# Attention masks rebuilt as 64-wide factored blocks, with the set-up work moved to earlier steps

A Trainium2 kernel in Tile, reviewed for correctness before it was run.

## The reference

~~~python
import numpy as np
import jax
import jax.numpy as jnp
def _softmax(x, axis=-1):
    return jax.nn.softmax(x, axis=axis)
def _gelu(x):
    return jax.nn.gelu(x, approximate=True)
def _silu(x):
    return jax.nn.silu(x)
def _sigmoid(x):
    return jax.nn.sigmoid(x)
def _layernorm(x, axis=-1, eps=1e-05):
    m = jnp.mean(x, axis=axis, keepdims=True)
    v = jnp.var(x, axis=axis, keepdims=True)
    return (x - m) / jnp.sqrt(v + eps)
def _scatter_add(tgt, idx, src, axis=0):
    return tgt.at[idx].add(src)
def _segment_sum(src, seg, n):
    return jax.ops.segment_sum(src, seg, n)
kernel_name = 'mk_sandwich_d1_jaxref_r8_993c89'
def setup_inputs(seed: int=0):
    np.random.seed(seed)
    _w = jnp.asarray
    def _L0_attn_setup():
        import jax, jax.numpy as jnp
        import numpy as np
        B, S, SE, H, NH = (1, 256, 256, 128, 16)
        HD = H // NH
        INNER = 4 * H
        EPS = 1e-05
        def layer_norm(x, g, b):
            mu = jnp.mean(x, axis=-1, keepdims=True)
            var = jnp.mean(jnp.square(x - mu), axis=-1, keepdims=True)
            return (x - mu) * jax.lax.rsqrt(var + EPS) * g + b
        def split_heads(x):
            b, t, _ = x.shape
            return x.reshape(b, t, NH, HD).transpose(0, 2, 1, 3)
        def merge_heads(x):
            b, nh, t, hd = x.shape
            return x.transpose(0, 2, 1, 3).reshape(b, t, nh * hd)
        def _attn_core(q, k, v, extra_bias=None, causal_bool=False, tril_diag2_additive=False):
            w = jnp.einsum('bhqd,bhkd->bhqk', q, k) / jnp.sqrt(jnp.asarray(HD, q.dtype))
            ql, kl = (q.shape[-2], k.shape[-2])
            neg = jnp.finfo(w.dtype).min
            if causal_bool:
                mask = jnp.tril(jnp.ones((ql, kl), bool))
                w = jnp.where(mask[None, None], w, neg)
            if tril_diag2_additive:
                cm = jnp.tril(jnp.ones((ql, kl), w.dtype), k=2)
                w = w + jnp.where(cm == 0, neg, jnp.zeros((), w.dtype))[None, None]
            if extra_bias is not None:
                w = w + extra_bias[:, None, None, :]
            w = jax.nn.softmax(w, axis=-1)
            return jnp.einsum('bhqk,bhkd->bhqd', w, v)
        key = jax.random.key(seed)
        ks = jax.random.split(key, 16)
        n = lambda k, shp: jax.random.normal(k, shp, jnp.float32) * 0.02
        return {'hidden_states': jax.random.normal(ks[0], (B, S, H), jnp.float32), 'encoder_hidden_states': jax.random.normal(ks[1], (B, SE, H), jnp.float32), 'scorer_logits': jax.random.normal(ks[2], (B, SE), jnp.float32), 'ln1_g': jnp.ones((H,), jnp.float32), 'ln1_b': jnp.zeros((H,), jnp.float32), 'c_attn_w': n(ks[3], (H, 3 * H)), 'c_attn_b': jnp.zeros((3 * H,), jnp.float32), 'attn_proj_w': n(ks[4], (H, H)), 'attn_proj_b': jnp.zeros((H,), jnp.float32), 'lnx_g': jnp.ones((H,), jnp.float32), 'lnx_b': jnp.zeros((H,), jnp.float32), 'q_attn_w': n(ks[5], (H, H)), 'q_attn_b': jnp.zeros((H,), jnp.float32), 'x_kv_w': n(ks[6], (H, 2 * H)), 'x_kv_b': jnp.zeros((2 * H,), jnp.float32), 'x_proj_w': n(ks[7], (H, H)), 'x_proj_b': jnp.zeros((H,), jnp.float32), 'ln2_g': jnp.ones((H,), jnp.float32), 'ln2_b': jnp.zeros((H,), jnp.float32), 'fc_w': n(ks[8], (H, INNER)), 'fc_b': jnp.zeros((INNER,), jnp.float32), 'mlp_proj_w': n(ks[9], (INNER, H)), 'mlp_proj_b': jnp.zeros((H,), jnp.float32)}
    _L0_attn_in = _L0_attn_setup()
    def _L0_ffn_setup():
        import jax, jax.numpy as jnp
        import numpy as np
        D_MODEL = 128
        FFN = 128
        N_EXPERTS = 8
        N_SHARED = 1
        TOP_K = 2
        B, S = (2, 256)
        def _swiglu(h):
            a, b = jnp.split(h, 2, axis=-1)
            return jax.nn.silu(a) * b
        key = jax.random.key(seed)
        ks = jax.random.split(key, 12)
        sc = 0.02
        return {'x': jax.random.normal(ks[0], (B, S, D_MODEL), dtype=jnp.float32), 'gate_w': jax.random.normal(ks[1], (D_MODEL, N_EXPERTS), dtype=jnp.float32) * sc, 'gate_b': jnp.zeros((N_EXPERTS,), dtype=jnp.float32), 'sw1': jax.random.normal(ks[2], (N_SHARED, D_MODEL, 2 * FFN), dtype=jnp.float32) * sc, 'sb1': jnp.zeros((N_SHARED, 2 * FFN), dtype=jnp.float32), 'sw2': jax.random.normal(ks[3], (N_SHARED, FFN, D_MODEL), dtype=jnp.float32) * sc, 'sb2': jnp.zeros((N_SHARED, D_MODEL), dtype=jnp.float32), 'rw1': jax.random.normal(ks[4], (N_EXPERTS, D_MODEL, 2 * FFN), dtype=jnp.float32) * sc, 'rb1': jnp.zeros((N_EXPERTS, 2 * FFN), dtype=jnp.float32), 'rw2': jax.random.normal(ks[5], (N_EXPERTS, FFN, D_MODEL), dtype=jnp.float32) * sc, 'rb2': jnp.zeros((N_EXPERTS, D_MODEL), dtype=jnp.float32)}
    _L0_ffn_in = _L0_ffn_setup()
    _d = {'L0_attn_hidden_states': _L0_attn_in['hidden_states'], 'L0_attn_encoder_hidden_states': _L0_attn_in['encoder_hidden_states'], 'L0_attn_scorer_logits': _L0_attn_in['scorer_logits'], 'L0_attn_ln1_g': _L0_attn_in['ln1_g'], 'L0_attn_ln1_b': _L0_attn_in['ln1_b'], 'L0_attn_c_attn_w': _L0_attn_in['c_attn_w'], 'L0_attn_c_attn_b': _L0_attn_in['c_attn_b'], 'L0_attn_attn_proj_w': _L0_attn_in['attn_proj_w'], 'L0_attn_attn_proj_b': _L0_attn_in['attn_proj_b'], 'L0_attn_lnx_g': _L0_attn_in['lnx_g'], 'L0_attn_lnx_b': _L0_attn_in['lnx_b'], 'L0_attn_q_attn_w': _L0_attn_in['q_attn_w'], 'L0_attn_q_attn_b': _L0_attn_in['q_attn_b'], 'L0_attn_x_kv_w': _L0_attn_in['x_kv_w'], 'L0_attn_x_kv_b': _L0_attn_in['x_kv_b'], 'L0_attn_x_proj_w': _L0_attn_in['x_proj_w'], 'L0_attn_x_proj_b': _L0_attn_in['x_proj_b'], 'L0_attn_ln2_g': _L0_attn_in['ln2_g'], 'L0_attn_ln2_b': _L0_attn_in['ln2_b'], 'L0_attn_fc_w': _L0_attn_in['fc_w'], 'L0_attn_fc_b': _L0_attn_in['fc_b'], 'L0_attn_mlp_proj_w': _L0_attn_in['mlp_proj_w'], 'L0_attn_mlp_proj_b': _L0_attn_in['mlp_proj_b'], 'L0_ffn_gate_w': _L0_ffn_in['gate_w'], 'L0_ffn_gate_b': _L0_ffn_in['gate_b'], 'L0_ffn_sw1': _L0_ffn_in['sw1'], 'L0_ffn_sb1': _L0_ffn_in['sb1'], 'L0_ffn_sw2': _L0_ffn_in['sw2'], 'L0_ffn_sb2': _L0_ffn_in['sb2'], 'L0_ffn_rw1': _L0_ffn_in['rw1'], 'L0_ffn_rb1': _L0_ffn_in['rb1'], 'L0_ffn_rw2': _L0_ffn_in['rw2'], 'L0_ffn_rb2': _L0_ffn_in['rb2']}
    _x0 = _d['L0_attn_hidden_states']
    _d['L0_attn_hidden_states'] = jax.random.normal(jax.random.fold_in(jax.random.key(seed), 1), (32, 256, 128), dtype=_x0.dtype)
    del _x0
    return _d
def reference(L0_attn_hidden_states, L0_attn_encoder_hidden_states, L0_attn_scorer_logits, L0_attn_ln1_g, L0_attn_ln1_b, L0_attn_c_attn_w, L0_attn_c_attn_b, L0_attn_attn_proj_w, L0_attn_attn_proj_b, L0_attn_lnx_g, L0_attn_lnx_b, L0_attn_q_attn_w, L0_attn_q_attn_b, L0_attn_x_kv_w, L0_attn_x_kv_b, L0_attn_x_proj_w, L0_attn_x_proj_b, L0_attn_ln2_g, L0_attn_ln2_b, L0_attn_fc_w, L0_attn_fc_b, L0_attn_mlp_proj_w, L0_attn_mlp_proj_b, L0_ffn_gate_w, L0_ffn_gate_b, L0_ffn_sw1, L0_ffn_sb1, L0_ffn_sw2, L0_ffn_sb2, L0_ffn_rw1, L0_ffn_rb1, L0_ffn_rw2, L0_ffn_rb2):
    def _L0_attn_ref(hidden_states, encoder_hidden_states, scorer_logits, ln1_g, ln1_b, c_attn_w, c_attn_b, attn_proj_w, attn_proj_b, lnx_g, lnx_b, q_attn_w, q_attn_b, x_kv_w, x_kv_b, x_proj_w, x_proj_b, ln2_g, ln2_b, fc_w, fc_b, mlp_proj_w, mlp_proj_b):
        import jax, jax.numpy as jnp
        import numpy as np
        B, S, SE, H, NH = (1, 256, 256, 128, 16)
        HD = H // NH
        INNER = 4 * H
        EPS = 1e-05
        def layer_norm(x, g, b):
            mu = jnp.mean(x, axis=-1, keepdims=True)
            var = jnp.mean(jnp.square(x - mu), axis=-1, keepdims=True)
            return (x - mu) * jax.lax.rsqrt(var + EPS) * g + b
        def split_heads(x):
            b, t, _ = x.shape
            return x.reshape(b, t, NH, HD).transpose(0, 2, 1, 3)
        def merge_heads(x):
            b, nh, t, hd = x.shape
            return x.transpose(0, 2, 1, 3).reshape(b, t, nh * hd)
        def _attn_core(q, k, v, extra_bias=None, causal_bool=False, tril_diag2_additive=False):
            w = jnp.einsum('bhqd,bhkd->bhqk', q, k) / jnp.sqrt(jnp.asarray(HD, q.dtype))
            ql, kl = (q.shape[-2], k.shape[-2])
            neg = jnp.finfo(w.dtype).min
            if causal_bool:
                mask = jnp.tril(jnp.ones((ql, kl), bool))
                w = jnp.where(mask[None, None], w, neg)
            if tril_diag2_additive:
                cm = jnp.tril(jnp.ones((ql, kl), w.dtype), k=2)
                w = w + jnp.where(cm == 0, neg, jnp.zeros((), w.dtype))[None, None]
            if extra_bias is not None:
                w = w + extra_bias[:, None, None, :]
            w = jax.nn.softmax(w, axis=-1)
            return jnp.einsum('bhqk,bhkd->bhqd', w, v)
        residual = hidden_states
        x = layer_norm(hidden_states, ln1_g, ln1_b)
        qkv = x @ c_attn_w + c_attn_b
        q, k, v = jnp.split(qkv, 3, axis=-1)
        a = _attn_core(split_heads(q), split_heads(k), split_heads(v), causal_bool=True)
        a = merge_heads(a) @ attn_proj_w + attn_proj_b
        hidden_states = a + residual
        residual = hidden_states
        x = layer_norm(hidden_states, lnx_g, lnx_b)
        q = x @ q_attn_w + q_attn_b
        kv = encoder_hidden_states @ x_kv_w + x_kv_b
        k, v = jnp.split(kv, 2, axis=-1)
        a = _attn_core(split_heads(q), split_heads(k), split_heads(v), extra_bias=scorer_logits, tril_diag2_additive=True)
        a = merge_heads(a) @ x_proj_w + x_proj_b
        hidden_states = residual + a
        residual = hidden_states
        x = layer_norm(hidden_states, ln2_g, ln2_b)
        h = jax.nn.gelu(x @ fc_w + fc_b, approximate=True)
        hidden_states = residual + (h @ mlp_proj_w + mlp_proj_b)
        return hidden_states
    def _L0_ffn_ref(x, gate_w, gate_b, sw1, sb1, sw2, sb2, rw1, rb1, rw2, rb2):
        import jax, jax.numpy as jnp
        import numpy as np
        D_MODEL = 128
        FFN = 128
        N_EXPERTS = 8
        N_SHARED = 1
        TOP_K = 2
        B, S = (2, 256)
        def _swiglu(h):
            a, b = jnp.split(h, 2, axis=-1)
            return jax.nn.silu(a) * b
        hs = jnp.einsum('bsd,ndf->nbsf', x, sw1) + sb1[:, None, None, :]
        shared_out = jnp.einsum('nbsf,nfd->bsd', _swiglu(hs), sw2) + sb2.sum(0)
        probs = jax.nn.softmax(x @ gate_w + gate_b, axis=-1)
        topk_probs, topk_idx = jax.lax.top_k(probs, TOP_K)
        cw = jnp.sum(jax.nn.one_hot(topk_idx, N_EXPERTS, dtype=x.dtype) * topk_probs[..., None], axis=2)
        hr = jnp.einsum('bsd,edf->ebsf', x, rw1) + rb1[:, None, None, :]
        out_e = jnp.einsum('ebsf,efd->ebsd', _swiglu(hr), rw2) + rb2[:, None, None, :]
        routed_out = jnp.einsum('ebsd,bse->bsd', out_e, cw)
        return shared_out + routed_out
    x = L0_attn_hidden_states
    x = x + _layernorm(_L0_attn_ref(_layernorm(x, axis=-1), L0_attn_encoder_hidden_states, L0_attn_scorer_logits, L0_attn_ln1_g, L0_attn_ln1_b, L0_attn_c_attn_w, L0_attn_c_attn_b, L0_attn_attn_proj_w, L0_attn_attn_proj_b, L0_attn_lnx_g, L0_attn_lnx_b, L0_attn_q_attn_w, L0_attn_q_attn_b, L0_attn_x_kv_w, L0_attn_x_kv_b, L0_attn_x_proj_w, L0_attn_x_proj_b, L0_attn_ln2_g, L0_attn_ln2_b, L0_attn_fc_w, L0_attn_fc_b, L0_attn_mlp_proj_w, L0_attn_mlp_proj_b), axis=-1)
    x = x + _layernorm(_L0_ffn_ref(_layernorm(x, axis=-1), L0_ffn_gate_w, L0_ffn_gate_b, L0_ffn_sw1, L0_ffn_sb1, L0_ffn_sw2, L0_ffn_sb2, L0_ffn_rw1, L0_ffn_rb1, L0_ffn_rw2, L0_ffn_rb2), axis=-1)
    return x
_drawn_inputs = setup_inputs
def setup_inputs(seed=0):
    import zlib
    import numpy as np
    out = dict(_drawn_inputs(seed))
    spreads = {'L0_attn_ln1_g': (1.0, 0.6),
     'L0_attn_ln1_b': (0.0, 0.8),
     'L0_attn_c_attn_b': (0.0, 0.55),
     'L0_attn_attn_proj_b': (0.0, 0.1),
     'L0_attn_lnx_g': (1.0, 0.6),
     'L0_attn_lnx_b': (0.0, 0.8),
     'L0_attn_q_attn_b': (0.0, 0.8),
     'L0_attn_x_kv_b': (0.0, 0.583),
     'L0_attn_x_proj_b': (0.0, 0.1),
     'L0_attn_ln2_g': (1.0, 0.6),
     'L0_attn_ln2_b': (0.0, 2.0),
     'L0_attn_fc_b': (0.0, 0.569),
     'L0_attn_mlp_proj_b': (0.0, 0.276),
     'L0_ffn_gate_b': (0.0, 0.1),
     'L0_ffn_sb1': (0.0, 1.95),
     'L0_ffn_sb2': (0.0, 0.1),
     'L0_ffn_rb1': (0.0, 0.8),
     'L0_ffn_rb2': (0.0, 0.632)}
    factors = {'L0_attn_encoder_hidden_states': 8.0,
     'L0_attn_scorer_logits': 8.0,
     'L0_attn_c_attn_w': 8.0,
     'L0_attn_attn_proj_w': 3.602,
     'L0_attn_q_attn_w': 8.0,
     'L0_attn_x_kv_w': 8.0,
     'L0_attn_x_proj_w': 4.316,
     'L0_ffn_rw1': 8.0,
     'L0_ffn_rw2': 8.0,
     'L0_ffn_sw1': 4.766}
    for name, (base, spread) in spreads.items():
        noise = np.random.default_rng([zlib.crc32(name.encode()), seed]).standard_normal(out[name].shape)
        drawn = base * np.exp(spread * noise) if base else spread * noise
        out[name] = jnp.asarray(drawn.astype(out[name].dtype))
    for name, factor in factors.items():
        out[name] = (out[name] * factor).astype(out[name].dtype)
    return out
~~~

## The kernel before

This version passed the check below.

Parts that the change does not touch are left out, as marked.

~~~python
from contextlib import ExitStack
import concourse.bass as bass
import concourse.tile as tile
from concourse import mybir
from concourse._compat import with_exitstack
from concourse.masks import make_identity
F32 = mybir.dt.float32
BF16 = mybir.dt.bfloat16
AF = mybir.ActivationFunctionType
ALU = mybir.AluOpType
AX = mybir.AxisListType
PSUM = bass.MemoryType.PSUM
P = 128
D = 128
S = 256
NH = 16
HD = 8
NG = 4
NJ = 4
FF = 512
NE = 8
EPS = 1e-5
SCALE = HD ** -0.5
NEG = -1e30
LAG = 13
V_BUFS = 4
QK_BUFS = 4
AHEAD = 7
COLS = ["ln1_g", "ln1_b", "lnx_g", "lnx_b", "ln2_g", "ln2_b", "bq", "bk", "bqx", "bkx", "bv", "bvx"]
C_FC = len(COLS)
C_B1 = C_FC + FF // P
NCOL = C_B1 + 2 * (NE + 1)
R_BO, R_BOX, R_BM, R_SC = 0, D, 2 * D, 3 * D
R_GB = R_SC + S
NROW = R_GB + NE
@with_exitstack
def transformer_moe_kernel(ctx: ExitStack, tc: tile.TileContext, ins, out: bass.AP):
    nc = tc.nc
    x_in = ins["x"]
    NT = x_in.shape[0] // P
    NB = NT // 2
    const = ctx.enter_context(tc.tile_pool(name="const", bufs=1))
    h_all = const.tile([P, NT, D], F32, name="h_all")
    xv = x_in.rearrange("(n p) d -> p n d", p=P)
    cols = const.tile([P, NCOL], F32, name="cols")
    nc.scalar.dma_start(out=cols, in_=ins["cols"])
    rows = const.tile([P, NROW], F32, name="rows")
    def weight(name, shape, src, eng):
        t = const.tile(shape, F32, name=name)
# ... lines 50 to 60 left out
    c_of = {n: col(i) for i, n in enumerate(COLS)}
    def row(at, n):
        return rows[:, at : at + n]
    ident = const.tile([P, P], F32, name="ident")
    make_identity(nc, ident)
    ident_b = const.tile([P, P], BF16, name="ident_b")
    make_identity(nc, ident_b)
    nhalf = const.tile([P, 4], F32, name="nhalf")
    nc.gpsimd.memset(nhalf, -0.5)
    strips = const.tile([P, 9 * P + 2 * 32], BF16, name="strips")
    eyes = strips[:, 0 : 9 * P].rearrange("p (a n) -> p a n", n=P)
    eye = eyes[:, 0:4, :]
    eye_q = {False: eye, True: eyes[:, 4:9, :]}
    tri_q, tri_k = strips[:, 9 * P : 9 * P + 32], strips[:, 9 * P + 32 : 9 * P + 64]
    q_spare = {cross: const.tile([HD, S], BF16, name=f"q_spare{int(cross)}") for cross in (False, True)}
    k_spare = const.tile([HD, 3, S], BF16, name="k_spare")
    parts = const.tile([1, 3, S], BF16, name="parts")
    mod32 = const.tile([P, 3 * NJ], F32, name="mod32")
    div32 = const.tile([P, 4], F32, name="div32")
    pick = const.tile([P, NJ, P], BF16, name="pick")
    def spares():
        for cross, t in q_spare.items():
            nc.gpsimd.memset(t, 0.0)
            nc.gpsimd.affine_select(out=t, in_=t, compare_op=ALU.is_ge, fill=NEG, base=2 * cross,
                                    pattern=[[1, S]], channel_multiplier=-32)
        nc.gpsimd.memset(q_spare[True][0:1], 1.0)
        nc.gpsimd.memset(k_spare, 0.0)
        first = k_spare[:, 0, :]
        nc.gpsimd.memset(first, 1.0)
        nc.gpsimd.affine_select(out=first, in_=first, compare_op=ALU.is_ge, fill=0.0, base=0,
                                pattern=[[1, S]], channel_multiplier=-32)
        nc.gpsimd.affine_select(out=first, in_=first, compare_op=ALU.is_ge, fill=0.0, base=31,
                                pattern=[[-1, S]], channel_multiplier=32)
    def diagonals():
        nc.gpsimd.memset(strips[0:32], 0.0)
        for t, n, base in ((eye, 4, 0), (eye_q[True], 5, -2)):
            nc.gpsimd.affine_select(out=t[0:32], in_=t[0:32], compare_op=ALU.not_equal, fill=1.0, base=base,
                                    pattern=[[32, n], [-1, P]], channel_multiplier=1)
        for t, m in ((tri_q, 1), (tri_k, -1)):
            nc.gpsimd.affine_select(out=t[0:32], in_=t[0:32], compare_op=ALU.is_ge, fill=NEG, base=0,
                                    pattern=[[-m, 32]], channel_multiplier=m)
        for g in range(1, NG):
            nc.sync.dma_start(out=strips[32 * g : 32 * g + 32], in_=strips[0:32])
    def logit_parts():
        left = const.tile([1, S], F32, name="left")
        nc.vector.tensor_scalar(left, rows[0:1, R_SC : R_SC + S], -3e38, None, ALU.max)
        for i in range(3):
            nc.vector.tensor_copy(parts[:, i, :], left)
            if i < 2:
                nc.vector.tensor_tensor(left, left, parts[:, i, :], ALU.subtract)
    def picks():
# ... lines 112 to 114 left out
        pick_j = const.tile([P, NJ], F32, name="pick_j")
        nc.vector.tensor_reduce(pick_j, mod32.rearrange("p (t j) -> p j t", j=NJ), AX.X, ALU.add)
        nc.vector.tensor_copy(pick, pick_j.unsqueeze(2).to_broadcast([P, NJ, P]))
    bqs = const.tile([P, 2], F32, name="bqs")
    nc.vector.tensor_scalar(bqs[:, 0:1], c_of["bq"], SCALE, None, ALU.mult)
    nc.vector.tensor_scalar(bqs[:, 1:2], c_of["bqx"], SCALE, None, ALU.mult)
    ps = ctx.enter_context(tc.tile_pool(name="ps", bufs=8, space=PSUM))
    def bank(name):
        return ps.tile([P, 512], F32, tag="ps", name=name)
    out_bias = {cross: const.tile([P, 1, D], F32, name=f"out_bias{int(cross)}") for cross in (False, True)}
    def out_biases():
        for cross, name, w, at in ((False, "bv", wo, R_BO), (True, "bvx", wox, R_BOX)):
            wide = const.tile([P, P], F32, name=f"{name}_wide")
            nc.vector.tensor_copy(wide, c_of[name].to_broadcast([P, P]))
            pb = bank("pb")
            nc.tensor.matmul(pb[:, 0:D], lhsT=wide, rhs=w, start=True, stop=True)
            nc.vector.tensor_tensor(out_bias[cross][:, 0, :], pb[:, 0:D], row(at, D), ALU.add)
    def moments(pool, srcs, tag):
        n = len(srcs)
        st = pool.tile([P, n, 6], F32, tag=f"st{tag}", name="st")
        mv = pool.tile([P, n, 2], F32, tag=f"mv{tag}", name="mv")
        for i, s in enumerate(srcs):
            nc.vector.bn_stats(st[:, i, :], s)
            nc.vector.bn_aggr(mv[:, i, :], st[:, i, :])
        return mv
    def rsqrt(pool, mv, mul, add, tag):
        n = mv.shape[1]
        r = pool.tile([P, n], F32, tag=f"r{tag}", name="r")
# ... lines 143 to 147 left out
    with ExitStack() as actx:
        wk = actx.enter_context(tc.tile_pool(name="wk", bufs=3))
        wl = actx.enter_context(tc.tile_pool(name="wl", bufs=5))
        wtp = actx.enter_context(tc.tile_pool(name="wtp", bufs=1))
        kx = actx.enter_context(tc.tile_pool(name="kx", bufs=1))
        dram = actx.enter_context(tc.tile_pool(name="dram", bufs=1, space=bass.MemoryType.DRAM))
        def transposed(srcs, g, b, dst):
# ... lines 155 to 158 left out
            if g is None:
                nc.scalar.copy(dst, pt[:, 0:n])
            else:
                nc.scalar.activation(dst, pt[:, 0:n], AF.Identity, bias=b, scale=g)
        def query_rows(name):
            return dram.tile([NJ, 32, 4, S], BF16, name=name)
        def key_rows(name):
            return dram.tile([NJ, 32, 4, 3, S], BF16, name=name)
        q_rows = {cross: [query_rows(f"q{int(cross)}{i}") for i in range(QK_BUFS)] for cross in (False, True)}
        k_rows = [key_rows(f"k{i}") for i in range(QK_BUFS)]
        kx_rows = key_rows("kx")
        def fill_spare(d, src):
            n = len(src.shape) - 1
            if n == 1:
                to = d.rearrange("c (g d) i t -> d (c g) i t", d=HD)[:, :, 3, :]
                nc.sync.dma_start(out=to, in_=src.unsqueeze(1).to_broadcast([HD, NJ * NG, S]))
            else:
                to = d.rearrange("c (g d) i j t -> d (c g) i (j t)", d=HD)[:, :, 3, :]
                nc.sync.dma_start(out=to, in_=src.rearrange("d j t -> d (j t)").unsqueeze(1).to_broadcast([HD, NJ * NG, 3 * S]))
        def projected(*todo):
            n = len(todo)
            pq = bank("pq")
            for i, (w, xT, _, _, _) in enumerate(todo):
                nc.tensor.matmul(pq[:, i * S : i * S + S], lhsT=w, rhs=xT, start=True, stop=True)
            x = wk.tile([P, n, S], F32, tag="qk", name="qk", bufs=2)
            for i, (_, _, bias, scale, _) in enumerate(todo):
                nc.scalar.activation(x[:, i, :], pq[:, i * S : i * S + S], AF.Identity, bias=bias, scale=scale)
            p = wk.tile([P, n, 3, S], BF16, tag="qkp", name="qkp", bufs=2)
# ... lines 187 to 189 left out
            nc.gpsimd.tensor_tensor(p[:, :, 2, :], x, p[:, :, 1, :], ALU.subtract)
            for i, (_, _, _, _, d) in enumerate(todo):
                if len(d.shape) == 4:
                    nc.sync.dma_start(out=d.rearrange("c m i t -> (c m) i t")[:, 0:3, :], in_=p[:, i])
                else:
                    nc.sync.dma_start(
                        out=d.rearrange("c m i j t -> (c m) i (j t)")[:, 0:3, :],
                        in_=p[:, i].rearrange("p j t -> p (j t)").unsqueeze(1).to_broadcast([P, 3, 3 * S]))
        def load_queries(t, d):
            nc.sync.dma_start(out=t, in_=d.rearrange("c m i t -> (m i) c t"))
        def load_keys(t, d):
            nc.sync.dma_start(out=t.rearrange("p c j t -> p c (j t)"), in_=d.rearrange("c m i j t -> (m i) c (j t)"))
        qs = {cross: [kx.tile([P, NJ, S], BF16, name=f"qs{int(cross)}{i}") for i in range(QK_BUFS)]
              for cross in (False, True)}
        krs = [kx.tile([P, NJ, 3, S], BF16, name=f"kr{i}") for i in range(QK_BUFS)]
        krx = kx.tile([P, NJ, 3, S], BF16, name="krx")
        WINDOW = (0, 32, 82, 114)
        VW = 164
        def of_heads(t, n):
            return t.rearrange("p s (j x) -> p s j x", x=41)[:, :, :, 0:n]
        def values(w, xT, dst):
            pv = bank("pv")
            for t in range(2):
                nc.tensor.matmul(pv[:, t * D : (t + 1) * D], lhsT=xT[:, t * P : (t + 1) * P], rhs=w,
                                 start=True, stop=True)
            for t in range(2):
                nc.scalar.copy(of_heads(dst[:, t], HD),
                               pv[:, t * D : (t + 1) * D].rearrange("p (s j d) -> p s j d", j=NJ, d=HD))
        v_pads = [kx.tile([P, 2, NG, VW], F32, name=f"vpad{i}") for i in range(V_BUFS)]
        v_cross = kx.tile([P, 2, NG, VW], F32, name="vpadx")
        def value_frame(t):
            nc.vector.memset(t, 0.0)
            for kb in range(2):
                nc.vector.memset(of_heads(t[:, kb], HD + 1)[:, :, :, HD : HD + 1], 1.0)
        mps = {}
        for cross in (False, True):
            for qb in range(2):
                for i in range(2):
                    mps[cross, qb, i] = kx.tile([P, NG, 32], BF16, name=f"mparts{int(cross)}{qb}{i}")
        def max_frames(cross):
            for qb in range(2):
                for i in range(2):
                    nc.gpsimd.memset(mps[cross, qb, i], 0.0)
        encT = kx.tile([P, S], F32, name="encT")
        def encoder_rows():
            fill_spare(kx_rows, k_spare)
            to = kx_rows.rearrange("c (g d) i j t -> d (c g) i (j t)", d=HD)[0:1, :, 3, :]
            nc.sync.dma_start(out=to, in_=parts.rearrange("d j t -> d (j t)").unsqueeze(1).to_broadcast([1, NJ * NG, 3 * S]))
        def encoder_turned():
            transposed([enc[:, 0, :], enc[:, 1, :]], None, None, encT)
        def encoder_keys():
            projected((wkvx[:, 0:D], encT, c_of["bkx"], 1.0, kx_rows))
            load_keys(krx, kx_rows)
        def encoder_values():
            value_frame(v_cross)
            values(wkvx[:, D : 2 * D], encT, v_cross)
        held = {}
        def take(key, x):
            assert key not in held, key
            held[key] = x
        def give(key, x):
            assert held.pop(key) is x
        class Attention:
            def __init__(self, b, cross):
                self.b, self.cross = b, cross
                self.hs = [h_all[:, 2 * b + t, :] for t in range(2)]
                self.ms, self.mp, self.wts, self.avs, self.done = {}, {}, {}, {}, 0
            def load(self):
                self.x = wl.tile([P, 2, D], F32, tag="x", name="x")
                nc.sync.dma_start(out=self.x, in_=xv[:, 2 * self.b : 2 * self.b + 2, :])
            def spares(self):
                i = self.b % QK_BUFS
                fill_spare(q_rows[self.cross][i], q_spare[self.cross])
                if not self.cross:
                    fill_spare(k_rows[i], k_spare)
            def stats(self):
                srcs = self.hs if self.cross else [self.x[:, t, :] for t in range(2)]
                self.mv = moments(wk, srcs, "a")
                if self.cross:
                    self.r = rsqrt(wk, self.mv, 1.0, EPS, "a")
                else:
                    self.r = rsqrt(wk, self.mv, 1.0 + EPS, EPS * EPS, "b")
                    self.r1 = rsqrt(wk, self.mv, 1.0, EPS, "a")
            def normed_in(self):
                self.xn = wk.tile([P, 2, D], F32, tag="xn", name="xn")
                for t in range(2):
                    normed(self.xn[:, t, :], self.hs[t] if self.cross else self.x[:, t, :], self.mv, self.r, t)
            def normed_rows(self):
                for t in range(2):
                    normed(self.hs[t], self.x[:, t, :], self.mv, self.r1, t)
            def biased(self):
                h = h_all[:, 2 * self.b : 2 * self.b + 2, :]
                nc.gpsimd.tensor_tensor(h, h, out_bias[self.cross].to_broadcast([P, 2, D]), ALU.add)
            def turned(self):
                self.xT = wk.tile([P, S], F32, tag="xT", name="xT")
                n = "lnx" if self.cross else "ln1"
                transposed([self.xn[:, 0, :], self.xn[:, 1, :]], c_of[n + "_g"], c_of[n + "_b"], self.xT)
            def projections(self):
# ... lines 288 to 291 left out
                if self.cross:
                    projected((wqx, self.xT, bqs[:, 1:2], SCALE, dq))
                    load_queries(self.qs, dq)
                    self.kr, self.vp = krx, v_cross
                    return
                take(("kr", i), self)
                self.kr = krs[i]
                projected((wqkv[:, 0:D], self.xT, bqs[:, 0:1], SCALE, dq),
                          (wqkv[:, D : 2 * D], self.xT, c_of["bk"], 1.0, k_rows[i]))
                load_queries(self.qs, dq)
                load_keys(self.kr, k_rows[i])
            def values(self):
                take(("v", self.b % V_BUFS), self)
                self.vp = v_pads[self.b % V_BUFS]
                if self.b < V_BUFS:
                    value_frame(self.vp)
                values(wqkv[:, 2 * D : 3 * D], self.xT, self.vp)
            def query_halves(self):
                out = []
                for qb in range(2):
                    n = 4 if qb == 0 and not self.cross else 2
                    out += [(qb, range(j, j + n), gp) for j in range(0, NJ, n) for gp in range(2)]
                return out
            def maxima(self, qb, js, gp):
                nk = S if qb else (P + 2 if self.cross else P)
                n = len(js)
                if qb not in self.ms:
                    self.ms[qb] = wl.tile([P, NG, NJ], F32, tag="m", name="m")
                m = self.ms[qb]
                work, tiles = {}, []
                for g in (2 * gp, 2 * gp + 1):
                    st = slice(32 * g, 32 * g + 32)
                    t3 = bank("sc")[:, 0 : n * nk].rearrange("p (c k) -> p c k", k=nk)
                    tiles.append((g, t3))
                    todo = [(nk, t3[:, c, :], self.qs[st, j, qb * P : qb * P + P], self.kr[st, j, part, 0:nk],
                             (c, part) == (0, 0)) for c, j in enumerate(js) for part in range(3)]
                    for a in range(5 if self.cross and not qb else 4):
                        k0 = qb * P + 32 * a
                        w = min(32, nk - k0)
                        todo.append((n * w, t3[:, :, k0 : k0 + w], eye_q[self.cross][st, a, :],
                                     tri_q[st, 0:w].unsqueeze(1).to_broadcast([32, n, w]), False))
                    work[g] = todo
                def after():
                    for g, t3 in tiles:
                        nc.vector.tensor_reduce(m[:, g, js[0] : js[0] + n], t3, AX.X, ALU.max, negate=True)
                return work, after
            def split(self, qb):
                m = self.ms[qb]
                mp = self.mp[qb] = mps[self.cross, qb, self.b % 2]
                r = wk.tile([P, NG, NJ], F32, tag="mr", name="mr")
                for i in range(3):
                    p = mp[:, :, NJ * i : NJ * i + NJ]
                    nc.gpsimd.tensor_copy(p, m if i == 0 else r)
                    if i < 2:
                        nc.gpsimd.tensor_tensor(r, m if i == 0 else r, p, ALU.subtract)
            def turned_maxima(self, qb):
                if qb == 0:
                    self.mT = wl.tile([P, S], BF16, tag="mT", name="mT")
                pt = ps.tile([P, P], BF16, tag="ps", name="pt_m")
                nc.tensor.transpose(pt, self.mp[qb].rearrange("p g r -> p (g r)"), ident_b)
                nc.scalar.copy(self.mT[:, qb * P : qb * P + P], pt)
            def key_halves(self):
                blocks = [(0, 0), (1, 0), (0, 2), (1, 2)] if self.cross else [(0, 0), (1, 0), (0, 2)]
                return [(kb, range(j, j + (4 if kb and not self.cross else 2)), gp) for kb, j in blocks for gp in range(2)]
            def queries(self, kb):
                q0 = 0 if kb == 0 else (P - 2 if self.cross else P)
                return q0, S - q0
            def weights(self, kb, js, gp):
                q0, nq = self.queries(kb)
                n = len(js)
                work, tiles = {}, []
                for g in (2 * gp, 2 * gp + 1):
                    st = slice(32 * g, 32 * g + 32)
                    t = bank("st")[:, 0 : n * nq]
                    t3 = t.rearrange("p (c q) -> p c q", q=nq)
                    tiles.append((g, t))
                    todo = []
                    for c, j in enumerate(js):
                        for part in range(3):
                            todo.append((nq, t3[:, c, :], self.kr[st, j, part, kb * P : kb * P + P],
                                         self.qs[st, j, q0:S], (c, part) == (0, 0)))
                        todo.append((nq, t3[:, c, :], pick[st, j, :], self.mT[st, q0:S], False))
                    for a in range(4):
                        at = 32 * a - (2 if self.cross and kb == 0 else 0)
                        skip = max(0, -at)
                        w = 32 - skip
                        todo.append((n * w, t3[:, :, at + skip : at + 32], eye[st, a, :],
                                     tri_k[st, skip:32].unsqueeze(1).to_broadcast([32, n, w]), False))
                    work[g] = todo
                def after():
                    for g, t in tiles:
                        half = n * nq <= 260
                        w = wtp.tile([P, 260 if half else 512], F32, tag=f"wt{int(half)}", name="wt",
                                     bufs=8 if half else 18)
                        nc.scalar.activation(w[:, 0 : n * nq], t, AF.Exp)
                        for c, j in enumerate(js):
                            self.wts[kb, g, j] = w[:, c * nq : (c + 1) * nq]
                    self.done += 1
                    if self.done == len(self.key_halves()):
                        give(("qs", self.cross, self.b % QK_BUFS), self)
                        if not self.cross:
                            give(("kr", self.b % QK_BUFS), self)
                return work, after
            def weighted(self, h):
                av = bank("av")[:, 0:S]
                todo = []
                for kb in range(2):
                    at, n = self.queries(kb)
                    todo += [(kb, j, g, at, n) for j in (2 * h, 2 * h + 1) for g in range(NG)]
                for i, (kb, j, g, at, n) in enumerate(todo):
                    nc.tensor.matmul(
                        av[32 * g : 32 * g + 32, at : at + n],
                        lhsT=self.vp[:, kb, g, WINDOW[j] : WINDOW[j] + 32], rhs=self.wts[kb, g, j],
                        start=i < NG, stop=i >= len(todo) - NG, skip_group_check=True)
                avs = self.avs[h] = wk.tile([P, S], F32, tag="avs", name="avs", bufs=6)
                nc.scalar.copy(avs, av)
                if h:
                    self.wts = {}
                    if not self.cross:
                        give(("v", self.b % V_BUFS), self)
            def back(self):
                pa = bank("pa").rearrange("p (t h r) -> p t h r", t=2, h=2)
# ... lines 414 to 416 left out
                rec = wk.tile([P, 2, 2, NG, 2], F32, tag="rec", name="rec")
                self.a = wk.tile([P, 2, NG, NJ, HD], F32, tag="a", name="a")
                for t in range(2):
                    of = pa[:, t].rearrange("p h (s r) -> p h s r", r=32)[:, :, :, 0:18].rearrange(
                        "p h s (j x) -> p h s j x", x=9)
                    nc.vector.reciprocal(rec[:, t], of[:, :, :, :, HD])
                    nc.vector.tensor_tensor(self.a[:, t].rearrange("p s (h j) d -> p h s j d", h=2), of[:, :, :, :, 0:HD],
                                            rec[:, t].unsqueeze(4).to_broadcast([P, 2, NG, 2, HD]), ALU.mult)
            def turned_back(self):
                pt = bank("pt_a")
# ... lines 427 to 429 left out
                self.aT = wk.tile([P, S], F32, tag="aT", name="aT")
                nc.scalar.copy(self.aT, pt[:, 0:S])
            def joined(self):
                po = bank("po")
                for t in range(2):
                    nc.tensor.matmul(po[:, t * D : t * D + D], lhsT=self.aT[:, t * P : t * P + P],
                                     rhs=wox if self.cross else wo, start=True, stop=True)
                nc.vector.tensor_tensor(h_all[:, 2 * self.b : 2 * self.b + 2, :],
                                        po[:, 0 : 2 * D].rearrange("p (t d) -> p t d", t=2),
                                        h_all[:, 2 * self.b : 2 * self.b + 2, :], ALU.add)
        def issue(*works):
            todo = {}
            for w in works:
                for g, t in w.items():
                    todo.setdefault(g, []).extend(t)
            done = dict.fromkeys(todo, 0)
            while todo:
                g = min(todo, key=lambda g: done[g])
                cost, dst, lhsT, rhs, start = todo[g].pop(0)
                done[g] += cost + 8
                nc.tensor.matmul(dst, lhsT=lhsT, rhs=rhs, start=start, stop=False, skip_group_check=True)
                if not todo[g]:
                    del todo[g]
        pairs = [(Attention(b, False), Attention(b, True)) for b in range(NB)]
        extra, filled = {}, {}
        def on(step, f, *args):
            extra.setdefault(step, []).append((f, args))
        def full(step, cost, f, *args):
            e = step + step % 2
            if filled.get(e, 0) + cost > 1.9 and filled.get(e + 2, 0) < filled.get(e, 0):
                e += 2
            filled[e] = filled.get(e, 0) + cost
            on(e, f, *args)
            return e
        by_query, by_key, first, free = {}, {}, {}, {}
        at = begun = ended = 0
        cross = True
        while ended < NB:
            ready = ended < begun and first[ended] <= at
            cross = begun == NB or (ready and not cross) or begun - ended == AHEAD
            if cross:
                x = pairs[ended][1]
                at = max(at, first[ended])
                ended += 1
            else:
                x = pairs[begun][0]
                begun += 1
            at = max(at, *(free.get((x.cross, what, x.b % n), at) for what, n in (("qk", QK_BUFS), ("v", V_BUFS))))
            at += at % 2
            halves, keys = x.query_halves(), x.key_halves()
            s = at
            at += len(halves)
            if not x.cross:
                on(s - 26, x.load)
            on(s - 20, x.stats)
            on(s - 17, x.normed_in)
            if not x.cross:
                on(s - 14, x.normed_rows)
            if x.b < QK_BUFS:
                on(s - 17, x.spares)
            on(s + 2, x.biased)
            e = full(s - 14, 0.35, x.turned)
            e = full(e + 2, 0.5 if x.cross else 0.9, x.projections)
            assert e <= s - 8, (e, s)
            if not x.cross:
                full(e + 2, 0.55, x.values)
            for i, h in enumerate(halves):
                by_query[s + i] = (x, h)
            for qb in range(2):
                last = s + max(i for i, h in enumerate(halves) if h[0] == qb)
                on(last + 1, x.split, qb)
                e = full(last + 3, 0.13, x.turned_maxima, qb)
                assert e < s + LAG
            for i, h in enumerate(keys):
                by_key[s + LAG + i] = (x, h)
            end = s + LAG + len(keys)
            free[x.cross, "qk", x.b % QK_BUFS] = end + 14
            e = full(s + LAG + 5, 1.4, x.weighted, 0)
            e = full(max(e, end + 1), 1.4, x.weighted, 1)
            free[x.cross, "v", x.b % V_BUFS] = e + 12
            e = full(e + 2, 0.5, x.back)
            e = full(e + 2, 0.25, x.turned_back)
            e = full(e + 2, 0.6, x.joined)
            first[x.b] = e + 20
        on(-21, spares)
        on(-11, diagonals)
        on(-9, picks)
        on(-7, max_frames, False)
        on(1, out_biases)
        full(6, 0.5, encoder_turned)
        on(6, logit_parts)
        on(7, encoder_rows)
        full(9, 0.5, encoder_keys)
        full(11, 0.5, encoder_values)
        on(14, max_frames, True)
        E = mybir.EngineType
        with tc.manual_schedule(engines={E.PE, E.Activation, E.DVE, E.Pool}):
            s = min(extra) // 2 * 2 - 1
            while s <= max(extra):
                works = []
                for t in (s, s + 1):
                    works += [x.maxima(*h) for x, h in [by_query[t]]] if t in by_query else []
                    works += [x.weights(*h) for x, h in [by_key[t]]] if t in by_key else []
                issue(*[w for w, _ in works])
                for _, after in works:
# ... lines 535 to 539 left out
    late = ctx.enter_context(tc.tile_pool(name="late", bufs=1))
    x_all = late.tile([P, NT, D], F32, name="x_all")
    wfc = late.tile([P, FF], F32, name="wfc")
    nc.sync.dma_start(out=wfc, in_=ins["fc_w"])
    wmlp = late.tile([P, FF // P, D], F32, name="wmlp")
    nc.sync.dma_start(out=wmlp, in_=ins["mlp_proj_w"].rearrange("(c p) d -> p c d", p=P))
    wgate = late.tile([P, NE], F32, name="wgate")
# ... lines 547 to 549 left out
    w1 = late.tile([P, NE + 1, 2 * D], F32, name="w1")
    w2 = late.tile([P, NE + 1, D], F32, name="w2")
# ... lines 552 to 556 left out
    lg = late.tile([P, NT, NE], F32, name="lg")
    CH = 4
    NCH = NT // CH
    cwp = late.tile([P, NT, 32], BF16, name="cwp")
    nc.gpsimd.memset(cwp, 0.0)
    nc.gpsimd.memset(cwp[:, :, 3 * NE : 3 * NE + 1], 1.0)
    rank = late.tile([P, NE], F32, name="rank")
    for e in range(NE):
        nc.gpsimd.memset(rank[:, e : e + 1], float(NE - e))
    bias2 = late.tile([P, D], F32, name="bias2")
    nc.gpsimd.memset(bias2, 0.0)
    for t in range(4):
        for i in range(3):
            at = 32 * t + NE * i
            nc.sync.dma_start(out=bias2[at : at + NE, :], in_=ins["rb2"])
        nc.sync.dma_start(out=bias2[32 * t + 3 * NE : 32 * t + 3 * NE + 1, :], in_=ins["sb2"])
    bias3 = late.tile([P, 3, D], BF16, name="bias3")
# ... lines 574 to 579 left out
    GC = 4
    def choose(pool, k):
        n = GC * CH
        t0 = k * n
        def big_t(name):
            return pool.tile([P, n, NE], F32, tag=name, name=name)
        def small_t(name):
            return pool.tile([P, n], F32, tag=name, name=name)
        def bc(a):
            return a.unsqueeze(2).to_broadcast([P, n, NE])
        rank_b = rank.unsqueeze(1).to_broadcast([P, n, NE])
        def first_of(src, mx, name):
            at = big_t(f"at{name}")
            nc.vector.tensor_tensor(at, src, bc(mx), ALU.is_equal)
            nc.vector.tensor_tensor(at, at, rank_b, ALU.mult)
            top = small_t(f"top{name}")
            nc.vector.tensor_reduce(top, at, AX.X, ALU.max)
            one = big_t(f"one{name}")
            nc.vector.tensor_tensor(one, at, bc(top), ALU.is_equal)
            return one
        l = lg[:, t0 : t0 + n, :]
        mx1 = small_t("mx1")
        nc.vector.tensor_reduce(mx1, l, AX.X, ALU.max)
        pr = big_t("pr")
        nc.vector.tensor_tensor(pr, l, bc(mx1), ALU.subtract)
# ... lines 605 to 613 left out
        rest = big_t("rest")
        nc.vector.scalar_tensor_tensor(rest, one1, NEG, l, ALU.mult, ALU.add)
        mx2 = small_t("mx2")
        nc.vector.tensor_reduce(mx2, rest, AX.X, ALU.max)
        yield
        one2 = first_of(rest, mx2, "2")
# ... lines 620 to 624 left out
    ch_ = ctx.enter_context(tc.tile_pool(name="choose", bufs=1))
    with ExitStack() as mctx:
        wk = mctx.enter_context(tc.tile_pool(name="wkm", bufs=3))
        gp_ = mctx.enter_context(tc.tile_pool(name="gelu", bufs=3))
        def shift(mv, r, tag):
            s = wk.tile([P, CH], F32, tag=f"s{tag}", name="s")
# ... lines 631 to 635 left out
        class Chunk:
# ... lines 637 to 641 left out
            def wide(self, name, bufs):
                return wk.tile([P, CH, D], F32, tag=name, name=name, bufs=bufs)
# ... lines 644 to 651 left out
            def residual(self):
                self.h3 = self.wide("h3", 6)
                nc.gpsimd.tensor_tensor(self.h3, self.hs, row(R_BM, D).unsqueeze(1).to_broadcast([P, CH, D]), ALU.add)
            def turned(self):
                pt = bank("pt")
                for i in range(CH):
                    nc.tensor.transpose(pt[:, i * P : (i + 1) * P], self.xn[:, i, :], ident)
                self.xT = wk.tile([P, CH * P], F32, tag="xT", name="xT")
                nc.scalar.activation(self.xT, pt, AF.Identity, bias=c_of["ln2_b"], scale=c_of["ln2_g"])
            def up(self, f):
                if f == 0:
                    self.g = gp_.tile([P, FF // P, CH * P], F32, tag="g", name="g")
                pf = bank("pf")
                nc.tensor.matmul(pf, lhsT=wfc[:, f * P : (f + 1) * P], rhs=self.xT, start=True, stop=True)
                nc.scalar.activation(self.g[:, f, :], pf, AF.Gelu_apprx_tanh, bias=col(C_FC + f))
            def down(self):
# ... lines 668 to 693 left out
            def gate(self):
                pg = bank("pg")[:, 0 : CH * NE].rearrange("p (i e) -> p i e", e=NE)
                for i in range(CH):
                    t = self.c * CH + i
                    nc.tensor.matmul(pg[:, i, :], lhsT=xnT[:, t * P : (t + 1) * P], rhs=wgate, start=True, stop=True)
                nc.vector.tensor_tensor(
                    lg[:, self.sl, :], pg, row(R_GB, NE).unsqueeze(1).to_broadcast([P, CH, NE]), ALU.add)
        pieces = [(7, "norm_again"), (0, "stats_in")]
        for f in range(FF // P):
# ... lines 703 to 708 left out
        E = mybir.EngineType
# ... lines 710 to 716 left out
    hp = ctx.enter_context(tc.tile_pool(name="hp", bufs=4))
    wk = ctx.enter_context(tc.tile_pool(name="wke", bufs=3))
    ov = out.rearrange("(n p) d -> p n d", p=P)
    ON_ACT = (2, 4, 6)
    class Experts:
# ... lines 722 to 724 left out
        def spread(self):
            pw = ps.tile([P, P], BF16, tag="ps", name="pw")
            nc.tensor.transpose(pw, cwp[:, self.c * CH : (self.c + 1) * CH, :].rearrange("p t r -> p (t r)"), ident_b)
            self.cwd = wk.tile([P, CH, P], BF16, tag="cwd", name="cwd")
# ... lines 729 to 731 left out
        def up(self, e):
# ... lines 733 to 736 left out
            sa = wk.tile([P, CH * P], F32, tag="sa", name="sa")
            nc.scalar.activation(sa, pa, AF.Silu, bias=col(C_B1 + 2 * e))
            h = self.h[e] = hp.tile([P, CH * P], F32, tag="h", name="h")
            nc.vector.scalar_tensor_tensor(h, pb, col(C_B1 + 2 * e + 1), sa, ALU.add, ALU.mult)
        def down(self, e):
# ... lines 742 to 748 left out
            if e == NE:
                self.y = wk.tile([P, CH, D], F32, tag="y", name="y", bufs=2)
                nc.scalar.copy(self.y, po)
            elif e in ON_ACT:
                z = wk.tile([P, CH, D], F32, tag="z", name="z", bufs=4)
# ... lines 754 to 776 left out
    LATE = 2
# ... lines 778 to 792 left out
def kernel(**inputs):
# ... lines 794 to 826 left out
    for name, v in given.items():
        v = np.ascontiguousarray(v)
        arrays[f"in_{name}_dram"] = v
        ins[name] = nc.dram_tensor(f"in_{name}_dram", v.shape, mybir.dt.from_np(v.dtype), kind="ExternalInput").ap()
    o = nc.dram_tensor("out_dram", given["x"].shape, F32, kind="ExternalOutput").ap()
# ... lines 832 to 836 left out
~~~

## The change

The change replaces the four or five 32-wide diagonal mask matmuls of each score tile with two 64-wide ones. A triangle over 64 positions is written as a product of two 32-row bf16 factors, `by_q` and `by_k`, whose entries are HIGH, LOW or zero. The coarse key blocks of cross attention move by two positions so that both kinds of attention use the same triangle. Value frames, output biases and logit parts are prepared earlier, before the first steps that need them.

~~~diff
--- before.py
+++ after.py
@@ -66,40 +66,57 @@
     ident_b = const.tile([P, P], BF16, name="ident_b")
     make_identity(nc, ident_b)
     nhalf = const.tile([P, 4], F32, name="nhalf")
     nc.gpsimd.memset(nhalf, -0.5)
-    strips = const.tile([P, 9 * P + 2 * 32], BF16, name="strips")
-    eyes = strips[:, 0 : 9 * P].rearrange("p (a n) -> p a n", n=P)
-    eye = eyes[:, 0:4, :]
-    eye_q = {False: eye, True: eyes[:, 4:9, :]}
-    tri_q, tri_k = strips[:, 9 * P : 9 * P + 32], strips[:, 9 * P + 32 : 9 * P + 64]
+    strips = const.tile([P, 6 * P + 2 * 66], BF16, name="strips")
+    blocks = strips[:, 0 : 6 * P].rearrange("p (a n) -> p a n", n=P)
+    mask_q = blocks[:, 0:2, :]
+    mask_k = {False: blocks[:, 2:4, :], True: blocks[:, 4:6, :]}
+    by_q, by_k = strips[:, 6 * P : 6 * P + 66], strips[:, 6 * P + 66 : 6 * P + 132]
+    HIGH, LOW = 2.0 ** 126, 2.0 ** -36
     q_spare = {cross: const.tile([HD, S], BF16, name=f"q_spare{int(cross)}") for cross in (False, True)}
-    k_spare = const.tile([HD, 3, S], BF16, name="k_spare")
+    k_spare = {cross: const.tile([HD, 3, S], BF16, name=f"k_spare{int(cross)}") for cross in (False, True)}
     parts = const.tile([1, 3, S], BF16, name="parts")
     mod32 = const.tile([P, 3 * NJ], F32, name="mod32")
     div32 = const.tile([P, 4], F32, name="div32")
     pick = const.tile([P, NJ, P], BF16, name="pick")
-    def spares():
-        for cross, t in q_spare.items():
-            nc.gpsimd.memset(t, 0.0)
-            nc.gpsimd.affine_select(out=t, in_=t, compare_op=ALU.is_ge, fill=NEG, base=2 * cross,
-                                    pattern=[[1, S]], channel_multiplier=-32)
-        nc.gpsimd.memset(q_spare[True][0:1], 1.0)
-        nc.gpsimd.memset(k_spare, 0.0)
-        first = k_spare[:, 0, :]
+    def query_spares(cross):
+        q = q_spare[cross]
+        nc.gpsimd.memset(q, 0.0)
+        nc.gpsimd.affine_select(out=q, in_=q, compare_op=ALU.is_ge, fill=NEG, base=0,
+                                pattern=[[1, S]], channel_multiplier=-32)
+        if cross:
+            nc.gpsimd.memset(q[0:1], 1.0)
+    def key_spares(cross):
+        k = k_spare[cross]
+        nc.gpsimd.memset(k, 0.0)
+        first = k[:, 0, :]
         nc.gpsimd.memset(first, 1.0)
-        nc.gpsimd.affine_select(out=first, in_=first, compare_op=ALU.is_ge, fill=0.0, base=0,
-                                pattern=[[1, S]], channel_multiplier=-32)
-        nc.gpsimd.affine_select(out=first, in_=first, compare_op=ALU.is_ge, fill=0.0, base=31,
-                                pattern=[[-1, S]], channel_multiplier=32)
+        for m in (1, -1):
+            nc.gpsimd.affine_select(out=first, in_=first, compare_op=ALU.is_ge, fill=0.0,
+                                    base=-2 * cross if m == 1 else 31 + 2 * cross,
+                                    pattern=[[m, S]], channel_multiplier=-32 * m)
     def diagonals():
         nc.gpsimd.memset(strips[0:32], 0.0)
-        for t, n, base in ((eye, 4, 0), (eye_q[True], 5, -2)):
-            nc.gpsimd.affine_select(out=t[0:32], in_=t[0:32], compare_op=ALU.not_equal, fill=1.0, base=base,
-                                    pattern=[[32, n], [-1, P]], channel_multiplier=1)
-        for t, m in ((tri_q, 1), (tri_k, -1)):
-            nc.gpsimd.affine_select(out=t[0:32], in_=t[0:32], compare_op=ALU.is_ge, fill=NEG, base=0,
-                                    pattern=[[-m, 32]], channel_multiplier=m)
+        def where(t, base, c, m, fill):
+            nc.gpsimd.affine_select(out=t[0:32], in_=t[0:32], compare_op=ALU.is_ge, fill=fill, base=base - 2 * m,
+                                    pattern=[[m, 66]], channel_multiplier=c)
+        nc.gpsimd.memset(by_q[0:32], HIGH)
+        where(by_q, 0, 2, -1, LOW)
+        where(by_q, 1, 2, -1, 0.0)
+        nc.gpsimd.memset(by_k[0:32], -HIGH)
+        where(by_k, -2, -2, 1, -LOW)
+        where(by_k, -1, -2, 1, 0.0)
+        far = 200 * 31
+        where(by_q, far - 2, -200, -1, LOW)
+        where(by_q, far + 62, -200, -1, 0.0)
+        where(by_k, far - 2, -200, -1, -LOW)
+        where(by_k, far + 62, -200, -1, -HIGH)
+        for a in range(2):
+            nc.vector.tensor_copy(mask_q[0:32, a, 64 * a : 64 * a + 64], by_q[0:32, 2:66])
+            nc.vector.tensor_copy(mask_k[False][0:32, a, 64 * a : 64 * a + 64], by_k[0:32, 2:66])
+        nc.vector.tensor_copy(mask_k[True][0:32, 0, 0:66], by_k[0:32])
+        nc.vector.tensor_copy(mask_k[True][0:32, 1, 66:P], by_k[0:32, 2:64])
         for g in range(1, NG):
             nc.sync.dma_start(out=strips[32 * g : 32 * g + 32], in_=strips[0:32])
     def logit_parts():
         left = const.tile([1, S], F32, name="left")
@@ -231,18 +248,17 @@
                 for i in range(2):
                     nc.gpsimd.memset(mps[cross, qb, i], 0.0)
         encT = kx.tile([P, S], F32, name="encT")
         def encoder_rows():
-            fill_spare(kx_rows, k_spare)
+            fill_spare(kx_rows, k_spare[True])
             to = kx_rows.rearrange("c (g d) i j t -> d (c g) i (j t)", d=HD)[0:1, :, 3, :]
             nc.sync.dma_start(out=to, in_=parts.rearrange("d j t -> d (j t)").unsqueeze(1).to_broadcast([1, NJ * NG, 3 * S]))
         def encoder_turned():
             transposed([enc[:, 0, :], enc[:, 1, :]], None, None, encT)
         def encoder_keys():
             projected((wkvx[:, 0:D], encT, c_of["bkx"], 1.0, kx_rows))
             load_keys(krx, kx_rows)
         def encoder_values():
-            value_frame(v_cross)
             values(wkvx[:, D : 2 * D], encT, v_cross)
         held = {}
         def take(key, x):
             assert key not in held, key
@@ -260,9 +276,9 @@
             def spares(self):
                 i = self.b % QK_BUFS
                 fill_spare(q_rows[self.cross][i], q_spare[self.cross])
                 if not self.cross:
-                    fill_spare(k_rows[i], k_spare)
+                    fill_spare(k_rows[i], k_spare[False])
             def stats(self):
                 srcs = self.hs if self.cross else [self.x[:, t, :] for t in range(2)]
                 self.mv = moments(wk, srcs, "a")
                 if self.cross:
@@ -302,10 +318,8 @@
                 load_keys(self.kr, k_rows[i])
             def values(self):
                 take(("v", self.b % V_BUFS), self)
                 self.vp = v_pads[self.b % V_BUFS]
-                if self.b < V_BUFS:
-                    value_frame(self.vp)
                 values(wqkv[:, 2 * D : 3 * D], self.xT, self.vp)
             def query_halves(self):
                 out = []
                 for qb in range(2):
@@ -324,13 +338,13 @@
                     t3 = bank("sc")[:, 0 : n * nk].rearrange("p (c k) -> p c k", k=nk)
                     tiles.append((g, t3))
                     todo = [(nk, t3[:, c, :], self.qs[st, j, qb * P : qb * P + P], self.kr[st, j, part, 0:nk],
                              (c, part) == (0, 0)) for c, j in enumerate(js) for part in range(3)]
-                    for a in range(5 if self.cross and not qb else 4):
-                        k0 = qb * P + 32 * a
-                        w = min(32, nk - k0)
-                        todo.append((n * w, t3[:, :, k0 : k0 + w], eye_q[self.cross][st, a, :],
-                                     tri_q[st, 0:w].unsqueeze(1).to_broadcast([32, n, w]), False))
+                    for a in range(2):
+                        k0 = qb * P + 64 * a + 2 * self.cross
+                        w = min(64, nk - k0)
+                        todo.append((n * w, t3[:, :, k0 : k0 + w], mask_q[st, a, :],
+                                     by_k[st, 2 : 2 + w].unsqueeze(1).to_broadcast([32, n, w]), False))
                     work[g] = todo
                 def after():
                     for g, t3 in tiles:
                         nc.vector.tensor_reduce(m[:, g, js[0] : js[0] + n], t3, AX.X, ALU.max, negate=True)
@@ -370,14 +384,14 @@
                         for part in range(3):
                             todo.append((nq, t3[:, c, :], self.kr[st, j, part, kb * P : kb * P + P],
                                          self.qs[st, j, q0:S], (c, part) == (0, 0)))
                         todo.append((nq, t3[:, c, :], pick[st, j, :], self.mT[st, q0:S], False))
-                    for a in range(4):
-                        at = 32 * a - (2 if self.cross and kb == 0 else 0)
-                        skip = max(0, -at)
-                        w = 32 - skip
-                        todo.append((n * w, t3[:, :, at + skip : at + 32], eye[st, a, :],
-                                     tri_k[st, skip:32].unsqueeze(1).to_broadcast([32, n, w]), False))
+                    more = 2 if self.cross and kb else 0
+                    for a in range(2):
+                        at = 64 * a + (more if a else 0)
+                        w = 64 if a else 64 + more
+                        todo.append((n * w, t3[:, :, at : at + w], mask_k[self.cross][st, a, :],
+                                     by_q[st, 66 - w : 66].unsqueeze(1).to_broadcast([32, n, w]), False))
                     work[g] = todo
                 def after():
                     for g, t in tiles:
                         half = n * nq <= 260
@@ -510,15 +524,21 @@
             e = full(e + 2, 0.5, x.back)
             e = full(e + 2, 0.25, x.turned_back)
             e = full(e + 2, 0.6, x.joined)
             first[x.b] = e + 20
-        on(-21, spares)
+        on(-21, query_spares, False)
+        on(-21, key_spares, False)
+        on(-21, value_frame, v_pads[0])
         on(-11, diagonals)
         on(-9, picks)
+        on(-9, out_biases)
+        on(-9, logit_parts)
+        for t in v_pads[1:] + [v_cross]:
+            on(-7, value_frame, t)
         on(-7, max_frames, False)
-        on(1, out_biases)
+        on(-5, query_spares, True)
+        on(3, key_spares, True)
         full(6, 0.5, encoder_turned)
-        on(6, logit_parts)
         on(7, encoder_rows)
         full(9, 0.5, encoder_keys)
         full(11, 0.5, encoder_values)
         on(14, max_frames, True)
~~~

## The check

The check is the build for the chip, then a run in the instruction-level simulator with its race detector on. The run must end, and the outputs must be finite and agree with the reference within bounds. The ways it can end:

A. it passes
B. a data race: two accesses to the same memory (SBUF, PSUM or DRAM) that nothing orders, a PSUM bank conflict among them
C. a semaphore race: a wait that different increments can meet, or an increment or clear that is not ordered with a wait and can change what the wait sees
D. deadlock or hang: instructions wait on each other for ever, whether the build finds the cycle, the simulator stops, or the run times out
E. NaN or inf turns up in an output or on the way
F. wrong values: finite, but they differ from the reference by more than the check allows
G. a read of memory that was never written or still holds another tile's data, or an access out of bounds
H. the build refuses the kernel: no space, an operand or instruction that the hardware rules do not allow, or a check of the builder such as low-precision accumulation
I. the chip stops the program with an error

## The review, before the run

**Mask algebra.** Write x = column − 2.

- For rows r ≤ 30, `by_q[r,x]` is HIGH for x ≤ 2r, LOW at 2r+1 and 0 above.
- For the same rows, `by_k[r,x]` is −HIGH for x ≥ 2r+2, −LOW at 2r+1 and 0 below.
- In these rows a product is nonzero only when an odd number lies in [q,k], so k < q gets exactly 0 from them. An odd diagonal gives −2^-72, which is negligible.
- Row 31 is rewritten by the `far` calls. `by_q` becomes HIGH at −2, LOW on −1..62 and 0 at 63. `by_k` becomes 0 at −2, −LOW on −1..62 and −HIGH at 63.
- That row masks (q=−2, k=−1) and (q≤62, k=63), each with −2^90.
- The pair (q=−1, k=0) gets only −2^-72 from the fine mask. It is query 127 against key 130, and the coarse row d=4 covers it: keys 130..161 are masked for q < 128.

**Coarse rows.** `key_spares(True)` selects keys 32d+2..32d+33, and `query_spares` masks t < 32d. Keys 0 and 1 are always legal. Row 0 is still replaced by 1 and the logit parts in `encoder_rows`.

**Ranges.** All of these line up:

- Cross maxima, qb=0: keys 2..65 and 66..129. For qb=1: 130..193 and 194..255 (w=62).
- Cross weights, kb=1: at=0, w=66 covers queries 126..191; at=66, w=64 covers 192..255. `mask_k[True]` uses columns 0..65 and 66..127.
- Self blocks are plain 64 by 64. No tile exceeds 512 fp32.

**PSUM.** Only the first matmul of each bank has start set, and the mask matmuls follow all score writes in each group's list. The moved `out_biases` takes two banks at −9. Their DVE readers come next in program order, so no slot cycle appears.

**Order of set-up.**

- `v_pads[0]` is framed at −21 and first filled at −10. `v_pads[1]` is framed at −7 and filled at −4.
- `v_cross` is framed at −7, before the encoder values at about 12.
- `query_spares(True)` at −5 precedes the first cross `spares`, which cannot come before about 29. `key_spares(True)` at 3 precedes `encoder_rows` at 7.
- `strips[0:32]` is fully memset, filled, then copied by DMA; Tile tracks these accesses. No new hand-written semaphore appears.

**Space.** `strips` shrinks from 2432 to 1800 bytes per partition, while `k_spare` doubles to 3072. Counting the visible attention-phase pools with 32-byte padding gives about 212,600 bytes. The Trainium skill's SBUF page gives about 208 KiB usable, which is 212,992. This is very tight but seems to fit. The late phase has hidden allocations and also carries the larger const pool.

**Numerics, the least trusted place:** `HIGH, LOW = 2.0 ** 126, 2.0 ** -36`.

HIGH·LOW = 2^90 is fine, but HIGH·HIGH also occurs. Take q=0, k=10, r=1: q ≤ 2 gives HIGH and k ≥ 4 gives −HIGH. The product is −2^252, far outside fp32, so PSUM receives −inf. This covers most of the masked triangle of every diagonal block, in both `maxima` and `weights`.

The old mask was NEG times 1, so every intermediate stayed finite. Finite factors were available: 2^61 and 2^-36 give at most about 31·2^122 in sum and still −2^25 next to the diagonal.

Following the −inf onward:

- All matmul operands are finite, so there is no 0·inf, and no +inf exists to make NaN.
- The max reduction always sees a finite legal key.
- The Trainium skill's ScalarE activation page says exp maps −Inf to 0.

The final values should therefore be right if infinities are tolerated. Nothing in the code keeps the intermediate finite, however. If the simulator checks instruction values for finiteness, it stops at the first self-attention diagonal mask matmul or at the `tensor_reduce` that reads it.

Chances: A 35%, B 2%, C 1%, D 2%, E 48%, F 3%, G 1%, H 7%, I 1%.

Forecast: E.

## The result

The version produced NaN or inf.

~~~text
NonfiniteError: sc_377 has 15376 nonfinite elements, 23.4619140625%
~~~

## The repair

A later version passed the same check. Against the failing version:

~~~diff
--- before.py
+++ after.py
@@ -66,19 +66,19 @@
     ident_b = const.tile([P, P], BF16, name="ident_b")
     make_identity(nc, ident_b)
     nhalf = const.tile([P, 4], F32, name="nhalf")
     nc.gpsimd.memset(nhalf, -0.5)
     strips = const.tile([P, 6 * P + 2 * 66], BF16, name="strips")
     blocks = strips[:, 0 : 6 * P].rearrange("p (a n) -> p a n", n=P)
     mask_q = blocks[:, 0:2, :]
     mask_k = {False: blocks[:, 2:4, :], True: blocks[:, 4:6, :]}
     by_q, by_k = strips[:, 6 * P : 6 * P + 66], strips[:, 6 * P + 66 : 6 * P + 132]
-    HIGH, LOW = 2.0 ** 126, 2.0 ** -36
+    HIGH, LOW = 2.0 ** 61, 2.0 ** -18
     q_spare = {cross: const.tile([HD, S], BF16, name=f"q_spare{int(cross)}") for cross in (False, True)}
     k_spare = {cross: const.tile([HD, 3, S], BF16, name=f"k_spare{int(cross)}") for cross in (False, True)}
     parts = const.tile([1, 3, S], BF16, name="parts")
     mod32 = const.tile([P, 3 * NJ], F32, name="mod32")
     div32 = const.tile([P, 4], F32, name="div32")
     pick = const.tile([P, NJ, P], BF16, name="pick")
     def query_spares(cross):
         q = q_spare[cross]
         nc.gpsimd.memset(q, 0.0)
~~~

## Why

**The cause.** `HIGH, LOW = 2.0 ** 126, 2.0 ** -36` gives the two mask factors magnitudes that fit in bf16 one at a time but not as a product. `nc.gpsimd.memset(by_q[0:32], HIGH)` and `nc.gpsimd.memset(by_k[0:32], -HIGH)`, trimmed by the `where` calls, leave HIGH in `by_q` for x ≤ 2r and −HIGH in `by_k` for x ≥ 2r+2, in rows r = 0 to 30. Both factors meet in one matmul, which `maxima` queues with operands `mask_q[st, a, :]` and `by_k[st, 2 : 2 + w]`. Where HIGH meets −HIGH the product is −2^252, beyond fp32. PSUM then holds −inf on top of a finite score.

**The count in the message.** A query q and key k within a 64-wide block become −inf when some even number e from 0 to 60 satisfies q ≤ e ≤ k − 2.

- Even q from 0 to 60 gives 62 − q keys, so 62 + 60 + … + 2 = 992.
- Odd q from 1 to 59 gives 61 − q keys, so 60 + 58 + … + 2 = 930.
- The total is 1922 of the block's 2016 masked pairs. Row 31 adds none here, because its nonzero products inside the block are LOW·LOW or HIGH·LOW.

In self attention with qb = 0, `query_halves` sets n to 4 and nk is 128. The tile then uses all 512 columns of its bank. Its mask has two blocks (`for a in range(2)`) for each of four heads, so 8 · 1922 = 15376. The bank has 128 · 512 = 65536 elements, and 15376 of them is 23.4619140625%. Both numbers match the message.

The same counting gives at most 4 · 1922 = 7688 for any other `sc` tile, because n is 2 there. So `sc_377` is a self-attention tile of the first query block.

**When it was seen.** With only the a = 0 mask matmul done, the bank would hold 7688 infinities. The reported count needs both, so the check fired after the a = 1 matmul. That fits the read by `nc.vector.tensor_reduce` in `after()`, though the message names only the tile and not the instruction.

**The repair.** One line changed: `HIGH, LOW = 2.0 ** 61, 2.0 ** -18`.

- HIGH·HIGH is now 2^122. Inside a plain block at most 31 rows can add it to one element (q = 0, k = 62 or 63). In the cross `weights` with kb = 1 the pair q = −2, k = 63 gets it from all 32 rows, because row 31 holds HIGH and −HIGH there. 32 · 2^122 is 2^127, still below the fp32 limit just under 2^128, so the sum is finite.
- HIGH·LOW is 2^43, about 8.8e12, which still masks the pairs next to the diagonal inside each mask block that no HIGH·HIGH term reaches, except query 127 against key 130 in cross attention, which the coarse rows mask.
- LOW·LOW is 2^-36, about 1.5e-11, so the legal pairs it touches are practically unchanged.

This cures the overflow rather than hiding it: no infinity is formed, and the mask still works. The same line cures the transposed mask in `weights`, which multiplies `mask_k` by `by_q`.

**Unrelated lines.** The `affine_select` geometry, the 64-wide blocks, the two-key shift of the cross spare rows, the split of `k_spare` and the earlier set-up steps all stand unchanged in the version that passed.

**Not settled.** No run shows what outputs the 2^126 version would have given with the finiteness check off.

## On a chip

Probably only the checker objects: in each of these score rows a finite legal key remains for the max, and the Trainium skill's page "ScalarE: Activation LUTs" gives exp of −Inf as 0 (measured). How the TensorEngine rounds a product of −2^252, and how the max reduction treats −inf, is stated by nothing shown, and no chip run is shown.

## The review in hindsight

The review reached the right letter and the right line. The deciding step was to multiply the two factors for one pair instead of judging each alone: "HIGH·LOW = 2^90 is fine, but HIGH·HIGH also occurs", worked out with q = 0, k = 10, r = 1.

It left open whether the stop would come at the first mask matmul or at the `tensor_reduce`. The message's count needs both mask matmuls and so excludes a stop right after the a = 0 one. The review could have prepared for this by counting infinities per block (1922) and per tile (8 blocks), instead of writing "most of the masked triangle".

Its own finite pair, 2^61 and 2^-36, shares HIGH with the repair. Its bound of about 31·2^122, and its −2^90 for row 31 at k = 63, overlook the pair q = −2, k = 63, where row 31 too multiplies HIGH by −HIGH; with 2^61 that sum is 2^127, still finite. The repair's LOW of 2^-18 gives a stronger mask beside the diagonal, −2^43 instead of −2^25.

## What to carry to other kernels

When a mask or bias is rewritten as a product of factors, bound every product of entries that can meet on one contraction row, then the sum over rows, against the fp32 range of the accumulator. A constant that fits bf16 can still overflow when multiplied by its partner. A later max or exp that would absorb −inf does not help if intermediates are checked for finiteness, so choose factors whose largest sum stays finite and whose smallest masking product is still large. When a tool reports a count of bad elements, derive it from the code's pattern: it can identify the tile and how far the accumulation had gone.
